# A change to a kernel

A Trainium2 kernel in raw Bass. Each change is traced through the code before it is run; then its result is given, and at the end why.

## The inputs

The reference program's inputs, by name, type and shape:

~~~text
x: float32 [4, 256, 256]
ctx_512: float32 [4, 256, 64]
g_xattn: float32 [1]
g_ffn: float32 [1]
L0_xattn_W_k: float32 [64, 64]
L0_xattn_b_k: float32 [64]
L0_xattn_ln_gamma: float32 [256]
L0_xattn_ln_beta: float32 [256]
L0_ffn_gate_w: float32 [256, 8]
L0_ffn_gate_b: float32 [8]
L0_ffn_w1: float32 [8, 256, 1024]
L0_ffn_b1: float32 [8, 1024]
L0_ffn_w2: float32 [8, 1024, 256]
L0_ffn_b2: float32 [8, 256]
~~~

## The kernel

This version passes the check below. Parts that the changes do not touch are left out, as marked.

~~~python
from contextlib import ExitStack
import numpy as np
import concourse.bass as bass
from concourse import mybir
ALU = mybir.AluOpType
ACT = mybir.ActivationFunctionType
F32 = mybir.dt.float32
F16 = mybir.dt.float16
BF16 = mybir.dt.bfloat16
I32 = mybir.dt.int32
U32 = mybir.dt.uint32
P = 128
X_SCALE = 2.0 ** 10
W_SCALE = 2.0 ** 10
H_SCALE = 2.0 ** 6
LN_EPS = 1e-5
SIM_EPS = 1e-6
def gated_block(nc, x, ctx_kv, g_xattn, g_ffn, w_k, b_k, ln_gamma, ln_beta,
                gate_w, gate_b, w1, b1, w2, b2, out):
    B, S, D = x.shape
    C = ctx_kv.shape[2]
    E, _, F = w1.shape
    N = B * S
    TT = N // P
    HB = S // P
    DC = D // P
    FC = F // P
    KTOP = 2
    JT = N // P
    MAXT = (KTOP * N + E * (P - 1)) // P
    PAD = P
    STG = 3
    CH = DC * F
    assert DC * F == FC * D and S == D and HB == 2 and DC == 2 and FC == 8 and E == 8
    xn_rows = nc.dram_tensor("xn_rows", (N + PAD, D), F32).ap()
    es = ExitStack()
    with es:
        def sb(name, shape, dt):
            return es.enter_context(nc.sbuf_tensor(name, shape, dt))
        def sem(name):
            return es.enter_context(nc.semaphore(name))
        bank = [es.enter_context(nc.psum_tensor(f"bank{i}", [P, 512], F32)) for i in range(8)]
# ... lines 43 to 47 left out
        ctx_sb = sb("ctx_sb", [P, TT, C], F32)
        shared = sb("shared", [P, N], F32)
        ctxT = shared[0:C + 1, :]
        atrow = shared[:, 0:N // 2].rearrange("p (t r) -> p t r", t=HB * KTOP)
        atcol = shared[:, N // 2:N].rearrange("p (t v c) -> p t v c", t=HB * KTOP, v=2)
        wk_sb = sb("wk_sb", [C, C], F32)
        wkT = sb("wkT", [C + 1, C], F32)
        kvT = sb("kvT", [C, N], F32)
# ... lines 56 to 66 left out
        b1_sb = sb("b1_sb", [P, E * FC], F32)
        gates = sb("gates", [P, 2], F32)
        gslot = sb("gslot", [P, 1], F32)
        ident = sb("ident", [P, P], F32)
        before = sb("before", [P, P], BF16)
# ... lines 72 to 102 left out
        rcf = sb("rcf", [P, TT, KTOP, 2], F32)
        tokm = sb("tokm", [P, TT], F32)
        entw = sb("entw", [P, TT, KTOP], F32)
        iota_r = sb("iota_r", [P, P], F32)
        iota_p = sb("iota_p", [P, 1], F32)
        padid = sb("padid", [P, E * JT], F32)
        ids = sb("ids", [P, E * JT], I32)
        wts = sb("wts", [P, E * JT], F32)
        cnti = sb("cnti", [1, E], I32)
        cntr = sb("cntr", [1, E], I32)
        ntile = sb("ntile", [1, E], I32)
        ntf = sb("ntf", [1, E], F32)
        zer8 = sb("zer8", [1, E], F32)
        cend = sb("cend", [1, E], F32)
        cendi = sb("cendi", [1, E], I32)
        giota = sb("giota", [1, MAXT + 2], F32)
        past = sb("past", [1, MAXT + 2, E], F32)
        pastn = sb("pastn", [1, MAXT + 2, E], F32)
        eg = sb("eg", [1, MAXT + 2], F32)
        sg = sb("sg", [1, MAXT + 2], F32)
        col1 = sb("col1", [1, MAXT + 2], F32)
        col2 = sb("col2", [1, MAXT + 2], F32)
        coli = sb("coli", [1, MAXT + 2], I32)
        egi = sb("egi", [1, MAXT + 2], I32)
        gidx = sb("gidx", [P, 1], I32)
        sidx = sb("sidx", [P, 1], I32)
        wcur = sb("wcur", [P, 1], F32)
# ... lines 130 to 137 left out
        ctx_in = sem("ctx_in")
# ... lines 139 to 141 left out
        consts = sem("consts")
        wk_t = sem("wk_t")
        wkT_ok = sem("wkT_ok")
        b1_t = sem("b1_t")
        b1_ok = sem("b1_ok")
        ctx_t = sem("ctx_t")
        ctxT_ok = sem("ctxT_ok")
        kv_mm = sem("kv_mm")
        kv_ok = sem("kv_ok")
        kvT_mm = sem("kvT_mm")
        kvT_ok = sem("kvT_ok")
        gate_in = sem("gate_in")
        ident_ok = sem("ident_ok")
        ones_row = sem("ones_row")
# ... lines 156 to 162 left out
        out_mm = sem("out_mm")
        outT_ok = sem("outT_ok")
# ... lines 165 to 178 left out
        mask_ok = sem("mask_ok")
        rank_mm = sem("rank_mm")
        slot_ok = sem("slot_ok")
        place_ok = sem("place_ok")
        place_mm = sem("place_mm")
        comb_ok = sem("comb_ok")
        comb_t = sem("comb_t")
# ... lines 186 to 191 left out
        plan_ok = sem("plan_ok")
        meta_ok = sem("meta_ok")
# ... lines 194 to 205 left out
        added = sem("added")
        ysb_free = sem("ysb_free")
        NSMALL = 5
        NCONST = 6
        STEPS = B + 2
        NW = 2 * E
        PEEL = 3
        EARLY = 4
        def w_dram(n):
            e, which = divmod(n, 2)
            src = w2 if which else w1
            return src[e].rearrange("(c p) n -> p c n", p=P)
        def w_stage(n, lo=0, hi=CH):
            return stage[:, n % STG, lo:hi]
        block = es.enter_context(nc.Block())
        @block.sync
        def _(sp):
            sp.dma_start(xs[:, 0:HB, :], x[0].rearrange("(h p) d -> p h d", p=P)).then_inc(x_in[0], 16)
            for b in range(1, B):
                sp.dma_start(xs[:, HB * b:HB * b + HB, :],
                             x[b].rearrange("(h p) d -> p h d", p=P)).then_inc(x_in[b], 16)
            sp.dma_start(gw[:, :, :], gate_w.rearrange("(c p) e -> p c e", p=P)).then_inc(gate_in, 16)
            sp.dma_start(gb[:, :], gate_b.partition_broadcast(P)).then_inc(gate_in, 16)
            sp.dma_start(b2_sb[:, :], b2).then_inc(gate_in, 16)
            def load_weights(n):
                if n >= STG:
                    sp.wait_ge(hi_ok, 4 * (n - STG + 1))
                    sp.wait_ge(lo_ok, 4 * (n - STG + 1))
                c = DC if n % 2 == 0 else FC
                sp.dma_start(w_stage(n).rearrange("p (c n) -> p c n", c=c), w_dram(n)).then_inc(w_in[n % STG], 16)
            for n in range(STG):
                load_weights(n)
            sp.wait_ge(consts, NCONST)
            sp.dma_start(xn_rows[N:N + PAD, :], zeros[:, :]).then_inc(pads_out, 16)
            sp.dma_start(out[N:N + PAD, :], zeros[:, :]).then_inc(pads_out, 16)
            for n in range(STG, NW):
                load_weights(n)
        @block.scalar
        def _(act):
            nc.scalar.preload_act_table(ACT.Exp)
            act.dma_start(ctx_sb[:, :, :], ctx_kv.rearrange("b (h p) c -> p (b h) c", p=P)).then_inc(ctx_in, 16)
            act.dma_start(wk_sb[:, :], w_k).then_inc(ctx_in, 16)
            act.dma_start(wkT[C:C + 1, :], b_k.unsqueeze(0)).then_inc(ctx_in, 16)
            act.dma_start(gates[:, 0:1], g_xattn.partition_broadcast(P)).then_inc(small_in, 16)
            act.dma_start(gates[:, 1:2], g_ffn.partition_broadcast(P)).then_inc(small_in, 16)
            act.dma_start(neggamma[:, :], ln_gamma.partition_broadcast(P)).then_inc(small_in, 16)
            act.dma_start(negbeta[:, :], ln_beta.partition_broadcast(P)).then_inc(small_in, 16)
            act.dma_start(b1_rows[:, :], b1.rearrange("e (c p) -> (e c) p", p=P)).then_inc(small_in, 16)
            act.wait_ge(wk_t, 1)
            nc.scalar.copy(wkT[0:C, :], bank[7][0:C, 0:C]).then_inc(wkT_ok, 1)
            for i in range(2):
                act.wait_ge(ctx_t, i + 1)
                nc.scalar.copy(ctxT[0:C, i * 512:i * 512 + 512], bank[i][0:C, :]).then_inc(ctxT_ok, 1)
            def kvT_copy(i):
                act.wait_ge(kvT_mm, i + 1)
                nc.scalar.copy(kvT[:, i * 512:i * 512 + 512], bank[5 - 2 * i][0:C, :]).then_inc(kvT_ok, 1)
            def x2T_copy(b):
                act.wait_ge(x2_t, b + 1)
                if b >= 1:
                    act.wait_ge(lg_mm, b)
                nc.scalar.copy(x2T[:, :, :].rearrange("p c s -> p (c s)"), bank[3][:, :]).then_inc(x2T_ok, 1)
            def normalise(b):
                act.wait_ge(rstd2_ok, b + 1)
                for h in range(HB):
                    i = HB * b + h
                    nc.scalar.activation(sim[:, b % 2, h, :], bank[4 + h][:, 0:S], ACT.Identity,
                                         bias=nmr[:, i:i + 1], scale=rstd[:, 1, i:i + 1]).then_inc(simn_ok, 1)
            def outT_copy(b):
                act.wait_ge(out_mm, b + 1)
                if b >= 1:
                    act.wait_ge(sim_mm, b)
                nc.scalar.mul(outT[:, :], bank[2][0:C, 0:S], float(D) ** -0.5).then_inc(outT_ok, 1)
            def exponentials(b):
                for h in range(HB):
                    i = HB * b + h
                    act.wait_ge(aff_ok, i + 1)
                    nc.scalar.activation(sim[:, b % 2, h, :], sim[:, b % 2, h, :], ACT.Exp,
                                         bias=negmax[:, i:i + 1], scale=-1.0,
                                         accum_out=esum[:, i:i + 1]).then_inc(exp_ok, 1)
            def second_exp(b):
                t = slice(HB * b, HB * b + HB)
                act.wait_ge(dif_ok, b + 1)
                nc.scalar.activation(e2[:, t], dif[:, t], ACT.Exp).then_inc(e2_ok, 1)
            def combT_copy(b):
                act.wait_ge(comb_t, b + 1)
                if b >= 1:
                    act.wait_ge(b2_mm, b)
                nc.scalar.copy(combT[:, :], bank[1][0:E, 0:HB * P]).then_inc(combT_ok, 1)
            def pT_copy(b):
                act.wait_ge(p_t, b + 1)
                if b >= 1:
                    act.wait_ge(out_mm, b)
                nc.scalar.copy(pT[:, :, :].rearrange("p c s -> p (c s)"), bank[0][:, :]).then_inc(pT_ok, 1)
            def high_part(n, q):
                if q == 0:
                    act.wait_ge(w_in[n % STG], 16 * (n // STG + 1))
                r = slice(q * CH // 4, (q + 1) * CH // 4)
                nc.scalar.activation(whi[:, n // 2, n % 2, r], w_stage(n)[:, r], ACT.Copy,
                                     scale=W_SCALE).then_inc(hi_ok, 1)
            def high_half(n):
                for q in range(4):
                    high_part(n, q)
            def store_normed(b):
                act.wait_ge(xn2_ok, HB * (b + 1))
                act.dma_start(xn_rows[b * S:b * S + S, :].rearrange("(h p) d -> p h d", p=P),
                              xn[:, HB * b:HB * b + HB, :]).then_inc(rows_out, 16)
            def store_residual(b):
                act.wait_ge(res_ok, b + 1)
                act.dma_start(out[b * S:b * S + S, :].rearrange("(h p) d -> p h d", p=P),
                              xs[:, HB * b:HB * b + HB, :]).then_inc(res_out, 16)
            def kv_copy(i):
                act.wait_ge(kv_mm, i + 1)
                nc.scalar.copy(kv[:, i * 4:i * 4 + 4, :].rearrange("p t c -> p (t c)"),
                               bank[4 + 2 * i][:, 0:4 * C]).then_inc(kv_ok, 1)
            kv_copy(0)
            pT_copy(0)
            kvT_copy(0)
            outT_copy(0)
            act.wait_ge(small_in, 16 * NSMALL)
            nc.scalar.activation(gates[:, :], gates[:, :], ACT.Tanh).then_inc(tanh_ok, 1)
            pT_copy(1)
            kvT_copy(1)
            kv_copy(1)
            act.wait_ge(b1_t, 1)
            nc.scalar.copy(b1_sb[:, :], bank[7][:, 0:E * FC]).then_inc(b1_ok, 1)
            high_half(0)
            for s in range(STEPS):
                if 0 <= s - 2 < B:
# ... lines 334 to 343 left out
                if s + 2 < B:
                    pT_copy(s + 2)
                if s == 0:
                    high_half(1)
                if s == 1:
                    high_half(2)
                if s == B:
                    combT_copy(0)
# ... lines 352 to 355 left out
            for b in range(1, B):
                store_residual(b)
            act.wait_ge(b1_ok, 1)
            act.wait_ge(plan_ok, 1)
            act.wait_ge(rows_out, 16 * B)
            nc.scalar.preload_act_table(ACT.Gelu_apprx_tanh)
            tile = act.alloc_register("act_tile")
            act.reg_mov(tile, 0)
            def token_high(n):
                act.wait_ge(xg_t, n)
                nc.scalar.activation(xhi[:, :, :].rearrange("p c t -> p (c t)"), bank[5][:, 0:D], ACT.Copy,
                                     scale=X_SCALE).then_inc(xhi_ok, 1)
# ... lines 368 to 401 left out
        def _(pool):
            pg = nc.gpsimd
            steps = [0]
            def link(ins):
                steps[0] += 1
                ins.then_inc(pool_step, 1)
                pool.wait_ge(pool_step, steps[0])
# ... lines 409 to 412 left out
            def deviation(k, b):
                t = slice(HB * b, HB * b + HB)
                return pg.tensor_tensor(rstd[:, k, t], veps[:, k, t], halfneg[:, 0:HB], ALU.pow)
            def normed(k, b):
                link(deviation(k, b))
                for i in range(HB * b, HB * b + HB):
                    ins = pg.tensor_scalar(xn[:, i, :], xs[:, i, :], mneg[:, k, i:i + 1], rstd[:, k, i:i + 1],
                                           ALU.add, ALU.mult)
                    ins.then_inc(xn1_ok if k == 0 else xn2_ok, 1)
# ... lines 422 to 425 left out
            pg.affine_select(out=before[:, :], in_=ones[:, :], compare_op=ALU.is_gt, fill=0.0, base=0,
                             pattern=[[1, P]], channel_multiplier=-1).then_inc(consts, 1)
            pg.memset(zeros[:, :], 0.0).then_inc(consts, 1)
            pg.iota(iota_e[:, :], [[1, E]], base=0, channel_multiplier=0,
                    allow_small_or_imprecise_dtypes=True).then_inc(consts, 1)
            pg.iota(giota[:, :], [[1, MAXT + 2]], base=0, channel_multiplier=0,
                    allow_small_or_imprecise_dtypes=True).then_inc(consts, 1)
            pg.iota(iota_r[:, :], [[1, P]], base=0, channel_multiplier=0,
                    allow_small_or_imprecise_dtypes=True).then_inc(consts, 1)
            pg.iota(iota_p[:, :], [[0, 1]], base=0, channel_multiplier=1,
                    allow_small_or_imprecise_dtypes=True).then_inc(consts, 1)
            link(pg.iota(tokm[:, :], [[P, TT]], base=-N, channel_multiplier=1,
                         allow_small_or_imprecise_dtypes=True))
            def place(b):
                pool.wait_ge(slot_ok, b + 1)
                if b == 0:
                    pool.wait_ge(kvT_mm, 2)
                    pool.wait_ge(kv_mm, 2)
                else:
                    pool.wait_ge(place_mm, b)
                for h in range(HB):
                    i = HB * b + h
                    for k in range(KTOP):
                        t = h * KTOP + k
                        pg.tensor_scalar(atrow[:, t, :], iota_r[:, :], rcf[:, i, k, 0:1], None, ALU.is_equal)
                        pg.tensor_scalar(atcol[:, t, 0, :], iota_r[:, 0:E * JT], rcf[:, i, k, 1:2],
                                         tokm[:, i:i + 1], ALU.is_equal, ALU.mult)
                        pg.tensor_scalar(atcol[:, t, 1, :], iota_r[:, 0:E * JT], rcf[:, i, k, 1:2],
                                         entw[:, i, k:k + 1], ALU.is_equal, ALU.mult).then_inc(place_ok, 1)
            def token_weights(b):
                t = slice(HB * b, HB * b + HB)
                link(pg.tensor_tensor(wmask[:, t, :, :].rearrange("p h k e -> p (h k) e"),
                                      mask[:, t, :, :].rearrange("p h k e -> p (h k) e"),
                                      wk2[:, t, :].rearrange("p h k -> p (h k)").unsqueeze(2).broadcast_to(
                                          [P, HB * KTOP, E]), ALU.mult))
                pg.tensor_tensor(comb[:, t, :], wmask[:, t, 0, :], wmask[:, t, 1, :], ALU.add).then_inc(comb_ok, 1)
            for s in range(STEPS):
                if s < B:
                    t = slice(HB * s, HB * s + HB)
                    pool.wait_ge(mv2_ok, s + 1)
                    link(deviation(1, s))
                    pg.tensor_tensor(nmr[:, t], mneg[:, 1, t], rstd[:, 1, t], ALU.mult).then_inc(rstd2_ok, 1)
                if 0 <= s - 1 < B:
                    pool.wait_ge(mv3_ok, s)
                    pool.wait_ge(p_t, s)
                    normed(2, s - 1)
                if 0 <= s - 2 < B:
                    place(s - 2)
                    token_weights(s - 2)
            pool.wait_ge(pads_out, 32)
            pool.wait_ge(rows_out, 16 * B)
            pool.wait_ge(plan_ok, 1)
            pool.wait_ge(meta_ok, 1)
            total = pool.value_load(cendi[0:1, E - 1:E], min_val=16, max_val=MAXT)
            def gather(g, first=False):
                col = pool.value_load(coli[0:1, bass.ds(g, 1)], min_val=0, max_val=E * JT - 1)
                if not first:
                    pool.wait_ge(xg_t, g)
                pg.tensor_copy(gidx[:, :], ids[:, bass.ds(col, 1)]
                               ).then_inc(gidx_ok, 1)
                pool.wait_ge(gidx_ok, 1)
                pool.indirect_dma_start(
                    out=xg[:, :], out_offset=None, in_=xn_rows,
                    in_offset=bass.IndirectOffsetOnAxis(gidx[:, :].bitcast(U32), 0)).then_inc(xg_in, 16)
                pool.sem_clear(gidx_ok)
            def add_rows(g, first=False):
                col = pool.value_load(coli[0:1, bass.ds(g, 1)], min_val=0, max_val=E * JT - 1)
                if not first:
# ... lines 494 to 516 left out
        def _(dve):
            v = nc.vector
            steps = [0]
            def link(ins):
                steps[0] += 1
                ins.then_inc(dve_step, 1)
                dve.wait_ge(dve_step, steps[0])
            def mark(ins):
                steps[0] += 1
                ins.then_inc(dve_step, 1)
            v.memset(ctxT[C:C + 1, :], 1.0).then_inc(ones_row, 1)
            mark(v.memset(zer8[:, :], 0.0))
            def tiles(b):
                return range(HB * b, HB * b + HB)
            def aggregate(k, b, eps, ready):
                t = slice(HB * b, HB * b + HB)
                dve.wait_ge(dve_step, steps[0])
                for i in tiles(b):
                    mark(v.bn_aggr(mv[:, k, i, :], st[:, k, i, :]))
                dve.wait_ge(dve_step, steps[0])
                mark(v.tensor_scalar(mneg[:, k, t], mv[:, k, t, 0], -1.0, None, ALU.mult))
                v.tensor_scalar(veps[:, k, t], mv[:, k, t, 1], eps, None, ALU.add).then_inc(ready, 1)
            def input_stats(b):
                dve.wait_ge(x_in[b], 16)
                for i in tiles(b):
                    mark(v.bn_stats(st[:, 0, i, :], xs[:, i, :]))
                aggregate(0, b, LN_EPS, mv1_ok)
            def sim_stats(b):
                for h in range(HB):
                    dve.wait_ge(sim_mm, HB * b + h + 1)
                    mark(v.bn_stats(st[:, 1, HB * b + h, :], bank[4 + h][:, 0:S]))
                aggregate(1, b, SIM_EPS, mv2_ok)
            def affine(b):
                dve.wait_ge(simn_ok, HB * (b + 1))
                link(v.tensor_tensor(sim[:, b % 2, :, :], sim[:, b % 2, :, :],
                                     neggamma[:, :].unsqueeze(1).broadcast_to([P, HB, S]), ALU.mult))
                for h in range(HB):
                    i = HB * b + h
                    v.tensor_tensor_reduce(sim[:, b % 2, h, :], sim[:, b % 2, h, :], negbeta[:, :], 1.0, 3.0e38,
                                           ALU.add, ALU.min, negmax[:, i:i + 1]).then_inc(aff_ok, 1)
            def residual(b):
                t = slice(HB * b, HB * b + HB)
                dve.wait_ge(exp_ok, HB * (b + 1))
                link(v.reciprocal(rsum[:, t], esum[:, t]))
                link(v.tensor_scalar(coef[:, t], rsum[:, t], gates[:, 0:1], None, ALU.mult))
                for h in range(HB):
                    i = HB * b + h
                    mark(v.scalar_tensor_tensor(out=xs[:, i, :], in0=sim[:, b % 2, h, :], scalar=coef[:, i:i + 1],
                                                in1=xs[:, i, :], op0=ALU.mult, op1=ALU.add))
                dve.wait_ge(dve_step, steps[0])
                for i in tiles(b):
                    mark(v.bn_stats(st[:, 2, i, :], xs[:, i, :]))
                aggregate(2, b, LN_EPS, mv3_ok)
            def top_two(b):
                t = slice(HB * b, HB * b + HB)
                dve.wait_ge(lg_mm, b + 1)
                link(v.tensor_tensor(lg[:, t, :], bank[6][:, 0:HB * E].rearrange("p (h e) -> p h e", h=HB),
                                     gb[:, :].unsqueeze(1).broadcast_to([P, HB, E]), ALU.add))
                for i in tiles(b):
                    mark(v.max(mx[:, i, :], lg[:, i, :]))
                dve.wait_ge(dve_step, steps[0])
                v.tensor_tensor(dif[:, t], mx[:, t, 1], mx[:, t, 0], ALU.subtract).then_inc(dif_ok, 1)
                for i in tiles(b):
                    mark(v.max_index(ix[:, i, :], mx[:, i, :], lg[:, i, :]))
                dve.wait_ge(dve_step, steps[0])
                link(v.tensor_copy(ixf[:, t, :], ix[:, t, 0:KTOP]))
                link(v.tensor_tensor(mask[:, t, :, :].rearrange("p h k e -> p (h k) e"),
                                     iota_e[:, :].unsqueeze(1).broadcast_to([P, HB * KTOP, E]),
                                     ixf[:, t, :].rearrange("p h k -> p (h k)").unsqueeze(2).broadcast_to(
                                         [P, HB * KTOP, E]), ALU.is_equal))
                v.tensor_tensor(mcount[:, t, :], mask[:, t, 0, :], mask[:, t, 1, :], ALU.add).then_inc(mask_ok, 1)
            def weights(b):
                t = slice(HB * b, HB * b + HB)
                dve.wait_ge(e2_ok, b + 1)
                link(v.tensor_scalar(den[:, t], e2[:, t], 1.0, None, ALU.add))
                link(v.reciprocal(wk2[:, t, 0], den[:, t]))
                link(v.tensor_tensor(wk2[:, t, 1], e2[:, t], wk2[:, t, 0], ALU.mult))
                mark(v.tensor_scalar(entw[:, t, :], wk2[:, t, :], gslot[:, 0:1], None, ALU.mult))
            def slots(b):
                t = slice(HB * b, HB * b + HB)
                dve.wait_ge(rank_mm, b + 1)
                link(v.tensor_tensor(rmask[:, t, :, :],
                                     bank[6][:, 32:32 + HB * E].rearrange("p (h e) -> p h e", h=HB).unsqueeze(2).broadcast_to(
                                         [P, HB, KTOP, E]),
                                     mask[:, t, :, :], ALU.mult))
                with nc.allow_low_precision(reason="whole numbers below 1024"):
                    link(v.tensor_reduce(ranki[:, t, :], rmask[:, t, :, :], mybir.AxisListType.X, ALU.add))
                mark(v.tensor_scalar(rc[:, t, :, 0], ranki[:, t, :], P - 1, None, ALU.bitwise_and))
                link(v.tensor_scalar(rhigh[:, t, :], ranki[:, t, :], 7, None, ALU.logical_shift_right))
                link(v.scalar_tensor_tensor(out=rc[:, t, :, 1], in0=ix[:, t, 0:KTOP].bitcast(I32), scalar=3,
                                            in1=rhigh[:, t, :], op0=ALU.logical_shift_left, op1=ALU.bitwise_or))
                v.tensor_copy(rcf[:, t, :, :], rc[:, t, :, :]).then_inc(slot_ok, 1)
            def bias_out(b):
                t = slice(HB * b, HB * b + HB)
                dve.wait_ge(b2_mm, b + 1)
                v.scalar_tensor_tensor(out=xs[:, t, :].rearrange("p h d -> p (h d)"), in0=bank[1][:, :],
                                       scalar=gates[:, 1:2], in1=xs[:, t, :].rearrange("p h d -> p (h d)"),
                                       op0=ALU.mult, op1=ALU.add).then_inc(res_ok, 1)
            def low_part(n, q):
                if q == 0:
                    dve.wait_ge(w_in[n % STG], 16 * (n // STG + 1))
                r = slice(q * CH // 4, (q + 1) * CH // 4)
                dve.wait_ge(hi_ok, 4 * n + q + 1)
                v.scalar_tensor_tensor(out=wlo[:, n // 2, n % 2, r], in0=w_stage(n)[:, r], scalar=W_SCALE,
                                       in1=whi[:, n // 2, n % 2, r], op0=ALU.mult,
                                       op1=ALU.subtract).then_inc(lo_ok, 1)
            for b in range(B):
                input_stats(b)
# ... lines 625 to 627 left out
            def low_half(n):
                for q in range(4):
                    low_part(n, q)
            for s in range(STEPS):
# ... lines 632 to 638 left out
                    low_half(0)
                if s == STEPS - 1:
                    bias_out(0)
                    low_half(2)
                if 0 <= s - 2 < B:
                    top_two(s - 2)
                if 0 <= s - 1 < B:
                    residual(s - 1)
                if s == STEPS - 2:
                    low_half(1)
                if 0 <= s - 2 < B:
                    weights(s - 2)
                    slots(s - 2)
            link(v.tensor_copy(cnti[:, :], bank[6][0:1, 64:64 + E]))
            link(v.tensor_scalar(cntr[:, :], cnti[:, :], P - 1, None, ALU.add))
            link(v.tensor_scalar(ntile[:, :], cntr[:, :], 7, None, ALU.logical_shift_right))
            link(v.tensor_copy(ntf[:, :], ntile[:, :]))
            link(v.tensor_tensor_scan(cend[:, :], ntf[:, :], zer8[:, :], 0.0, ALU.add, ALU.add))
            mark(v.tensor_copy(cendi[:, :], cend[:, :]))
            link(v.tensor_tensor(past[:, :, :], cend[:, :].unsqueeze(1).broadcast_to([1, MAXT + 2, E]),
                                 giota[:, :].unsqueeze(2).broadcast_to([1, MAXT + 2, E]), ALU.is_le))
            mark(v.tensor_tensor(pastn[:, :, :], past[:, :, :], ntf[:, :].unsqueeze(1).broadcast_to([1, MAXT + 2, E]),
                                 ALU.mult))
            link(v.tensor_reduce(eg[:, :], past[:, :, :], mybir.AxisListType.X, ALU.add))
            mark(v.tensor_scalar(egi[:, :], eg[:, :], float(FC), None, ALU.mult))
            link(v.tensor_reduce(sg[:, :], pastn[:, :, :], mybir.AxisListType.X, ALU.add))
            link(v.tensor_tensor(col1[:, :], giota[:, :], sg[:, :], ALU.subtract))
            link(v.scalar_tensor_tensor(out=col2[:, :], in0=eg[:, :], scalar=float(JT), in1=col1[:, :],
                                        op0=ALU.mult, op1=ALU.add))
            v.tensor_scalar(coli[:, :], col2[:, :], float(E * JT - 1), None, ALU.min).then_inc(plan_ok, 1)
            dve.wait_ge(place_mm, B)
            link(v.tensor_scalar(padid[:, :], bank[7][:, 0:E * JT], 0.0, iota_p[:, 0:1], ALU.is_equal, ALU.mult))
            v.tensor_copy(wts[:, :], bank[7][:, E * JT:2 * E * JT])
            v.scalar_tensor_tensor(out=ids[:, :], in0=bank[7][:, 0:E * JT], scalar=float(N), in1=padid[:, :],
                                   op0=ALU.add, op1=ALU.add).then_inc(meta_ok, 1)
            def token_low(n):
                dve.wait_ge(xhi_ok, n)
                v.scalar_tensor_tensor(out=xlo[:, :, :].rearrange("p c t -> p (c t)"), in0=bank[5][:, 0:D],
                                       scalar=X_SCALE, in1=xhi[:, :, :].rearrange("p c t -> p (c t)"),
                                       op0=ALU.mult, op1=ALU.subtract).then_inc(xlo_ok, 1)
            def expert_tile(chunk):
                g = dve.snap(tile, min_val=0, max_val=MAXT - 1)
                for q in range(FC // 2):
                    f = slice(2 * q, 2 * q + 2)
                    dve.wait_ge(act_ok, g * FC + 2 * q + 2)
                    v.tensor_scalar(hhi[:, f, :], hact[:, f, :], H_SCALE, None, ALU.mult).then_inc(hhi_ok, 1)
                    dve.wait_ge(hhi_ok, g * 4 + q + 1)
                    v.scalar_tensor_tensor(out=hlo[:, f, :], in0=hact[:, f, :], scalar=H_SCALE,
                                           in1=hhi[:, f, :], op0=ALU.mult, op1=ALU.subtract).then_inc(hsplit_ok, 1)
                token_low(g + 2)
                if chunk is not None:
                    for q in range(4):
                        low_part(chunk, q)
                dve.reg_add(tile, tile, 1)
            for b in range(1, B):
                bias_out(b)
            low_half(EARLY - 1)
            tile = dve.alloc_register("dve_tile")
            dve.reg_mov(tile, 0)
            token_low(1)
# ... lines 699 to 714 left out
        def _(pe):
            pe.wait_ge(ident_ok, 1)
            pe.wait_ge(ctx_in, 48)
            pe.transpose(bank[7][0:C, 0:C], wk_sb[:, :], ident[0:C, 0:C]).then_inc(wk_t, 1)
            for i in range(TT):
                t = pe.transpose(bank[i // 4][0:C, i % 4 * P:i % 4 * P + P], ctx_sb[:, i, :], ident[:, :])
                if i % 4 == 3:
                    t.then_inc(ctx_t, 1)
            pe.wait_ge(wkT_ok, 1)
            pe.wait_ge(ones_row, 1)
            def keys(i):
                pe.wait_ge(ctxT_ok, i + 1)
                pe.matmul(bank[5 - 2 * i][0:C, :], wkT[:, :], ctxT[:, i * 512:i * 512 + 512],
                          start=True, stop=True).then_inc(kvT_mm, 1)
            def values(i):
                pe.wait_ge(ctxT_ok, i + 1)
                for t in range(4):
                    m = pe.matmul(bank[4 + 2 * i][:, t * C:t * C + C], ctxT[:, (4 * i + t) * P:(4 * i + t + 1) * P],
                                  wkT[:, :], start=True, stop=True)
                m.then_inc(kv_mm, 1)
            def transpose_p(b):
                pe.wait_ge(xn1_ok, HB * (b + 1))
                if b == 0:
                    pe.wait_ge(ctxT_ok, 1)
                else:
                    pe.wait_ge(pT_ok, b)
                for h in range(HB):
                    for c in range(DC):
                        t = pe.transpose(bank[0][:, c * S + h * P:c * S + h * P + P],
                                         xn[:, HB * b + h, c * P:c * P + P], ident[:, :])
                t.then_inc(p_t, 1)
            def attend(b):
                pe.wait_ge(pT_ok, b + 1)
                pe.wait_ge(kv_ok, 1 + b // 2)
                if b >= 1:
                    pe.wait_ge(outT_ok, b)
                for c in range(DC):
                    m = pe.matmul(bank[2][0:C, 0:S], kv[:, HB * b + c, :], pT[:, c, :],
                                  start=(c == 0), stop=(c == DC - 1))
                m.then_inc(out_mm, 1)
            def similarities(b):
                pe.wait_ge(outT_ok, b + 1)
                pe.wait_ge(kvT_ok, 1 + b // 2)
                if b >= 1:
                    pe.wait_ge(simn_ok, HB * b)
                for h in range(HB):
                    pe.matmul(bank[4 + h][:, 0:S], outT[:, h * P:h * P + P], kvT[:, b * S:b * S + S],
                              start=True, stop=True).then_inc(sim_mm, 1)
            def logits(b):
                pe.wait_ge(xn2_ok, HB * (b + 1))
                if b == 0:
                    pe.wait_ge(kvT_ok, 2)
                    pe.wait_ge(gate_in, 48)
                else:
                    pe.wait_ge(x2T_ok, b)
                for h in range(HB):
                    for c in range(DC):
                        t = pe.transpose(bank[3][:, c * S + h * P:c * S + h * P + P],
                                         xn[:, HB * b + h, c * P:c * P + P], ident[:, :])
                t.then_inc(x2_t, 1)
                pe.wait_ge(x2T_ok, b + 1)
                if b == 0:
                    pe.wait_ge(kv_ok, 2)
                else:
                    pe.wait_ge(slot_ok, b)
                for h in range(HB):
                    for c in range(DC):
                        m = pe.matmul(bank[6][:, h * E:h * E + E], x2T[:, c, h * P:h * P + P], gw[:, c, :],
                                      start=(c == 0), stop=(c == DC - 1))
                m.then_inc(lg_mm, 1)
            def ranks(b):
                pe.wait_ge(mask_ok, b + 1)
                if b == 0:
                    pe.wait_ge(consts, NCONST)
                for h in range(HB):
                    i = HB * b + h
                    o = bank[6][:, 32 + h * E:32 + h * E + E]
                    m = pe.matmul(o, before[:, :], mcount[:, i, :], start=True, stop=(i == 0))
                    for k in range(i):
                        m = pe.matmul(o, ones[:, :], mcount[:, k, :], start=False, stop=(k == i - 1))
                if b == B - 1:
                    for k in range(TT):
                        m = pe.matmul(bank[6][:, 64:64 + E], ones[:, :], mcount[:, k, :],
                                      start=(k == 0), stop=(k == TT - 1))
                m.then_inc(rank_mm, 1)
            def place(b):
                pe.wait_ge(place_ok, HB * KTOP * (b + 1))
                if b == 0:
                    pe.wait_ge(b1_ok, 1)
                for t in range(HB * KTOP):
                    m = pe.matmul(bank[7][:, 0:2 * E * JT], atrow[:, t, :], atcol[:, t, :, :],
                                  start=(b == 0 and t == 0), stop=(b == B - 1 and t == HB * KTOP - 1))
                m.then_inc(place_mm, 1)
            def bias_rows(b):
                pe.wait_ge(comb_ok, b + 1)
                pe.wait_ge(ctxT_ok, 2)
                if b >= 1:
                    pe.wait_ge(res_ok, b)
                for h in range(HB):
                    t = pe.transpose(bank[1][0:E, h * P:h * P + P], comb[:, HB * b + h, :], ident[:, :])
                t.then_inc(comb_t, 1)
                pe.wait_ge(combT_ok, b + 1)
                for h in range(HB):
                    m = pe.matmul(bank[1][:, h * D:h * D + D], combT[:, h * P:h * P + P], b2_sb[:, :],
                                  start=True, stop=True)
                m.then_inc(b2_mm, 1)
            values(0)
            transpose_p(0)
            keys(0)
            attend(0)
            keys(1)
            similarities(0)
            transpose_p(1)
            values(1)
            pe.wait_ge(small_in, 16 * NSMALL)
            pe.transpose(bank[7][:, 0:E * FC], b1_rows[:, :], ident[0:E * FC, 0:E * FC]).then_inc(b1_t, 1)
            attend(1)
            for s in range(STEPS):
                if 0 <= s - 2 < B:
                    logits(s - 2)
                if 0 <= s - 3 < B:
                    place(s - 3)
                if s == STEPS - 1:
                    bias_rows(1)
                if 0 <= s - 2 < B:
                    ranks(s - 2)
                if s == B:
                    bias_rows(0)
                if s + 1 < B:
                    similarities(s + 1)
                if s + 2 < B:
                    transpose_p(s + 2)
                    attend(s + 2)
            place(B - 1)
            for b in range(2, B):
                bias_rows(b)
            pe.wait_ge(plan_ok, 1)
            tile = pe.alloc_register("pe_tile")
            pe.reg_mov(tile, 0)
            def transpose_tokens(n):
                pe.wait_ge(xg_in, n * 16)
                for c in range(DC):
                    t = pe.transpose(bank[5][:, c * P:c * P + P], xg[:, c * P:c * P + P], ident[:, :])
                t.then_inc(xg_t, 1)
# ... lines 859 to 899 left out
_INS = ['x', 'ctx_512', 'g_xattn', 'g_ffn', 'L0_xattn_W_k', 'L0_xattn_b_k', 'L0_xattn_ln_gamma', 'L0_xattn_ln_beta',
        'L0_ffn_gate_w', 'L0_ffn_gate_b', 'L0_ffn_w1', 'L0_ffn_b1', 'L0_ffn_w2', 'L0_ffn_b2']
def kernel(**inputs):
# ... lines 903 to 908 left out
    for name in _INS:
        a = _np.ascontiguousarray(inputs[name])
        arrays[f"in_{name}"] = a
        args.append(nc.dram_tensor(f"in_{name}", a.shape, _mybir.dt.from_np(a.dtype), kind="ExternalInput").ap())
    B, S, D = inputs['x'].shape
    out = nc.dram_tensor("out_rows", (B * S + 128, D), _mybir.dt.float32, kind="ExternalOutput").ap()
# ... lines 915 to 918 left out
~~~

## The check

Each version is built for the chip and then run in the instruction-level simulator with its race detector on. The run must end, and the outputs must be finite and agree with the reference within bounds. A version can fail by a data race, a semaphore race, a deadlock, NaN or inf, wrong values, a read of memory that it has not written, or a refusal by the build. The simulator fills memory that was never written with NaN and refuses most reads of bytes that still belong to an earlier tile. The race detector takes semaphore waits and drains, with what follows from them, as order. Queue order serves between TensorE's matmuls and transposes, except in the row-tile case below; on another engine it does not order a compute instruction's write after an earlier compute instruction's read, whatever the distance. It also counts as data races, when nothing orders them, two engines on one PSUM bank and 32-partition quadrant, reads included; two matmuls from different row tiles of one tiling mode into one bank and quadrant; and two Pool instructions in which different Q7 cores both read or both write the same 16 partitions, the cores being counted from each operand's start partition. A wait on an engine's compute instruction covers its earlier compute instructions. Most reads of SBUF or PSUM bytes last written under another tensor's name are refused, padding included.

## Change 1, to the kernel above

~~~diff
--- before.py
+++ after.py
@@ -108,9 +108,9 @@
         padid = sb("padid", [P, E * JT], F32)
         ids = sb("ids", [P, E * JT], I32)
         wts = sb("wts", [P, E * JT], F32)
-        cnti = sb("cnti", [1, E], I32)
         cntr = sb("cntr", [1, E], I32)
         ntile = sb("ntile", [1, E], I32)
+        ngap = sb("ngap", [1, E], F32)
         ntf = sb("ntf", [1, E], F32)
         zer8 = sb("zer8", [1, E], F32)
         cend = sb("cend", [1, E], F32)
@@ -118,12 +118,9 @@
         giota = sb("giota", [1, MAXT + 2], F32)
         past = sb("past", [1, MAXT + 2, E], F32)
         pastn = sb("pastn", [1, MAXT + 2, E], F32)
-        eg = sb("eg", [1, MAXT + 2], F32)
         sg = sb("sg", [1, MAXT + 2], F32)
         col1 = sb("col1", [1, MAXT + 2], F32)
-        col2 = sb("col2", [1, MAXT + 2], F32)
         coli = sb("coli", [1, MAXT + 2], I32)
-        egi = sb("egi", [1, MAXT + 2], I32)
         gidx = sb("gidx", [P, 1], I32)
         sidx = sb("sidx", [P, 1], I32)
         wcur = sb("wcur", [P, 1], F32)
@@ -179,7 +176,8 @@
         mask_ok = sem("mask_ok")
         rank_mm = sem("rank_mm")
         slot_ok = sem("slot_ok")
-        place_ok = sem("place_ok")
+        atrow_ok = sem("atrow_ok")
+        atcol_ok = sem("atcol_ok")
         place_mm = sem("place_mm")
         comb_ok = sem("comb_ok")
         comb_t = sem("comb_t")
@@ -206,7 +204,8 @@
         added = sem("added")
         ysb_free = sem("ysb_free")
         NSMALL = 5
-        NCONST = 6
+        KEYS = [(0, S, 5), (S, S, 3), (2 * S, 2 * S, 1)]
+        NCONST = 7
         STEPS = B + 2
         NW = 2 * E
         PEEL = 3
@@ -243,9 +242,9 @@
         @block.scalar
         def _(act):
             nc.scalar.preload_act_table(ACT.Exp)
-            act.dma_start(ctx_sb[:, :, :], ctx_kv.rearrange("b (h p) c -> p (b h) c", p=P)).then_inc(ctx_in, 16)
             act.dma_start(wk_sb[:, :], w_k).then_inc(ctx_in, 16)
             act.dma_start(wkT[C:C + 1, :], b_k.unsqueeze(0)).then_inc(ctx_in, 16)
+            act.dma_start(ctx_sb[:, :, :], ctx_kv.rearrange("b (h p) c -> p (b h) c", p=P)).then_inc(ctx_in, 16)
             act.dma_start(gates[:, 0:1], g_xattn.partition_broadcast(P)).then_inc(small_in, 16)
             act.dma_start(gates[:, 1:2], g_ffn.partition_broadcast(P)).then_inc(small_in, 16)
             act.dma_start(neggamma[:, :], ln_gamma.partition_broadcast(P)).then_inc(small_in, 16)
@@ -253,12 +252,13 @@
             act.dma_start(b1_rows[:, :], b1.rearrange("e (c p) -> (e c) p", p=P)).then_inc(small_in, 16)
             act.wait_ge(wk_t, 1)
             nc.scalar.copy(wkT[0:C, :], bank[7][0:C, 0:C]).then_inc(wkT_ok, 1)
-            for i in range(2):
+            def ctxT_copy(i):
                 act.wait_ge(ctx_t, i + 1)
-                nc.scalar.copy(ctxT[0:C, i * 512:i * 512 + 512], bank[i][0:C, :]).then_inc(ctxT_ok, 1)
+                nc.scalar.copy(ctxT[0:C, i * 512:i * 512 + 512], bank[1 + 5 * i][0:C, :]).then_inc(ctxT_ok, 1)
             def kvT_copy(i):
                 act.wait_ge(kvT_mm, i + 1)
-                nc.scalar.copy(kvT[:, i * 512:i * 512 + 512], bank[5 - 2 * i][0:C, :]).then_inc(kvT_ok, 1)
+                at, n, o = KEYS[i]
+                nc.scalar.copy(kvT[:, at:at + n], bank[o][0:C, 0:n]).then_inc(kvT_ok, 1)
             def x2T_copy(b):
                 act.wait_ge(x2_t, b + 1)
                 if b >= 1:
@@ -317,17 +317,16 @@
                 act.wait_ge(kv_mm, i + 1)
                 nc.scalar.copy(kv[:, i * 4:i * 4 + 4, :].rearrange("p t c -> p (t c)"),
                                bank[4 + 2 * i][:, 0:4 * C]).then_inc(kv_ok, 1)
+            ctxT_copy(0)
+            pT_copy(0)
             kv_copy(0)
-            pT_copy(0)
             kvT_copy(0)
             outT_copy(0)
+            ctxT_copy(1)
             act.wait_ge(small_in, 16 * NSMALL)
             nc.scalar.activation(gates[:, :], gates[:, :], ACT.Tanh).then_inc(tanh_ok, 1)
             pT_copy(1)
             kvT_copy(1)
-            kv_copy(1)
-            act.wait_ge(b1_t, 1)
-            nc.scalar.copy(b1_sb[:, :], bank[7][:, 0:E * FC]).then_inc(b1_ok, 1)
             high_half(0)
             for s in range(STEPS):
                 if 0 <= s - 2 < B:
@@ -344,8 +343,13 @@
                 if s + 2 < B:
                     pT_copy(s + 2)
                 if s == 0:
+                    kvT_copy(2)
+                    kv_copy(1)
+                    act.wait_ge(b1_t, 1)
+                    nc.scalar.copy(b1_sb[:, :], bank[7][:, 0:E * FC]).then_inc(b1_ok, 1)
+                if s == 2:
                     high_half(1)
-                if s == 1:
+                if s == 3:
                     high_half(2)
                 if s == B:
                     combT_copy(0)
@@ -434,26 +438,22 @@
                     allow_small_or_imprecise_dtypes=True).then_inc(consts, 1)
             pg.iota(iota_p[:, :], [[0, 1]], base=0, channel_multiplier=1,
                     allow_small_or_imprecise_dtypes=True).then_inc(consts, 1)
-            link(pg.iota(tokm[:, :], [[P, TT]], base=-N, channel_multiplier=1,
-                         allow_small_or_imprecise_dtypes=True))
-            def place(b):
+            pg.iota(tokm[:, :], [[P, TT]], base=-N, channel_multiplier=1,
+                    allow_small_or_imprecise_dtypes=True).then_inc(consts, 1)
+            def place_rows(b):
                 pool.wait_ge(slot_ok, b + 1)
                 if b == 0:
-                    pool.wait_ge(kvT_mm, 2)
+                    pool.wait_ge(kvT_mm, 3)
                     pool.wait_ge(kv_mm, 2)
                 else:
                     pool.wait_ge(place_mm, b)
                 for h in range(HB):
-                    i = HB * b + h
                     for k in range(KTOP):
-                        t = h * KTOP + k
-                        pg.tensor_scalar(atrow[:, t, :], iota_r[:, :], rcf[:, i, k, 0:1], None, ALU.is_equal)
-                        pg.tensor_scalar(atcol[:, t, 0, :], iota_r[:, 0:E * JT], rcf[:, i, k, 1:2],
-                                         tokm[:, i:i + 1], ALU.is_equal, ALU.mult)
-                        pg.tensor_scalar(atcol[:, t, 1, :], iota_r[:, 0:E * JT], rcf[:, i, k, 1:2],
-                                         entw[:, i, k:k + 1], ALU.is_equal, ALU.mult).then_inc(place_ok, 1)
+                        pg.tensor_scalar(atrow[:, h * KTOP + k, :], iota_r[:, :], rcf[:, HB * b + h, k, 0:1], None,
+                                         ALU.is_equal).then_inc(atrow_ok, 1)
             def token_weights(b):
                 t = slice(HB * b, HB * b + HB)
+                pool.wait_ge(slot_ok, b + 1)
                 link(pg.tensor_tensor(wmask[:, t, :, :].rearrange("p h k e -> p (h k) e"),
                                       mask[:, t, :, :].rearrange("p h k e -> p (h k) e"),
                                       wk2[:, t, :].rearrange("p h k -> p (h k)").unsqueeze(2).broadcast_to(
@@ -470,16 +470,18 @@
                     pool.wait_ge(p_t, s)
                     normed(2, s - 1)
                 if 0 <= s - 2 < B:
-                    place(s - 2)
+                    if s - 2 < B - 1:
+                        place_rows(s - 2)
                     token_weights(s - 2)
             pool.wait_ge(pads_out, 32)
             pool.wait_ge(rows_out, 16 * B)
             pool.wait_ge(plan_ok, 1)
-            pool.wait_ge(meta_ok, 1)
             total = pool.value_load(cendi[0:1, E - 1:E], min_val=16, max_val=MAXT)
             def gather(g, first=False):
                 col = pool.value_load(coli[0:1, bass.ds(g, 1)], min_val=0, max_val=E * JT - 1)
-                if not first:
+                if first:
+                    pool.wait_ge(meta_ok, 1)
+                else:
                     pool.wait_ge(xg_t, g)
                 pg.tensor_copy(gidx[:, :], ids[:, bass.ds(col, 1)]
                                ).then_inc(gidx_ok, 1)
@@ -606,6 +608,26 @@
                 link(v.scalar_tensor_tensor(out=rc[:, t, :, 1], in0=ix[:, t, 0:KTOP].bitcast(I32), scalar=3,
                                             in1=rhigh[:, t, :], op0=ALU.logical_shift_left, op1=ALU.bitwise_or))
                 v.tensor_copy(rcf[:, t, :, :], rc[:, t, :, :]).then_inc(slot_ok, 1)
+            def place_columns(b):
+                dve.wait_ge(slot_ok, b + 1)
+                if b == 0:
+                    dve.wait_ge(kvT_mm, 3)
+                    dve.wait_ge(kv_mm, 2)
+                else:
+                    dve.wait_ge(place_mm, b)
+                if b == B - 1:
+                    for h in range(HB):
+                        for k in range(KTOP):
+                            v.tensor_scalar(atrow[:, h * KTOP + k, :], iota_r[:, :], rcf[:, HB * b + h, k, 0:1],
+                                            None, ALU.is_equal).then_inc(atrow_ok, 1)
+                for h in range(HB):
+                    i = HB * b + h
+                    for k in range(KTOP):
+                        t = h * KTOP + k
+                        v.tensor_scalar(atcol[:, t, 0, :], iota_r[:, 0:E * JT], rcf[:, i, k, 1:2],
+                                        tokm[:, i:i + 1], ALU.is_equal, ALU.mult).then_inc(atcol_ok, 1)
+                        v.tensor_scalar(atcol[:, t, 1, :], iota_r[:, 0:E * JT], rcf[:, i, k, 1:2],
+                                        entw[:, i, k:k + 1], ALU.is_equal, ALU.mult).then_inc(atcol_ok, 1)
             def bias_out(b):
                 t = slice(HB * b, HB * b + HB)
                 dve.wait_ge(b2_mm, b + 1)
@@ -639,33 +661,30 @@
                     low_half(0)
                 if s == STEPS - 1:
                     bias_out(0)
-                    low_half(2)
+                    low_half(1)
                 if 0 <= s - 2 < B:
                     top_two(s - 2)
                 if 0 <= s - 1 < B:
                     residual(s - 1)
-                if s == STEPS - 2:
-                    low_half(1)
                 if 0 <= s - 2 < B:
                     weights(s - 2)
                     slots(s - 2)
-            link(v.tensor_copy(cnti[:, :], bank[6][0:1, 64:64 + E]))
-            link(v.tensor_scalar(cntr[:, :], cnti[:, :], P - 1, None, ALU.add))
+                    place_columns(s - 2)
+            bias_out(1)
+            link(v.tensor_scalar(cntr[:, :], bank[6][0:1, 64:64 + E], float(P - 1), None, ALU.add))
             link(v.tensor_scalar(ntile[:, :], cntr[:, :], 7, None, ALU.logical_shift_right))
             link(v.tensor_copy(ntf[:, :], ntile[:, :]))
+            mark(v.tensor_scalar(ngap[:, :], ntf[:, :], -1.0, float(JT), ALU.mult, ALU.add))
             link(v.tensor_tensor_scan(cend[:, :], ntf[:, :], zer8[:, :], 0.0, ALU.add, ALU.add))
             mark(v.tensor_copy(cendi[:, :], cend[:, :]))
             link(v.tensor_tensor(past[:, :, :], cend[:, :].unsqueeze(1).broadcast_to([1, MAXT + 2, E]),
                                  giota[:, :].unsqueeze(2).broadcast_to([1, MAXT + 2, E]), ALU.is_le))
-            mark(v.tensor_tensor(pastn[:, :, :], past[:, :, :], ntf[:, :].unsqueeze(1).broadcast_to([1, MAXT + 2, E]),
+            link(v.tensor_tensor(pastn[:, :, :], past[:, :, :], ngap[:, :].unsqueeze(1).broadcast_to([1, MAXT + 2, E]),
                                  ALU.mult))
-            link(v.tensor_reduce(eg[:, :], past[:, :, :], mybir.AxisListType.X, ALU.add))
-            mark(v.tensor_scalar(egi[:, :], eg[:, :], float(FC), None, ALU.mult))
             link(v.tensor_reduce(sg[:, :], pastn[:, :, :], mybir.AxisListType.X, ALU.add))
-            link(v.tensor_tensor(col1[:, :], giota[:, :], sg[:, :], ALU.subtract))
-            link(v.scalar_tensor_tensor(out=col2[:, :], in0=eg[:, :], scalar=float(JT), in1=col1[:, :],
-                                        op0=ALU.mult, op1=ALU.add))
-            v.tensor_scalar(coli[:, :], col2[:, :], float(E * JT - 1), None, ALU.min).then_inc(plan_ok, 1)
+            link(v.tensor_tensor(col1[:, :], giota[:, :], sg[:, :], ALU.add))
+            v.tensor_scalar(coli[:, :], col1[:, :], float(E * JT - 1), None, ALU.min).then_inc(plan_ok, 1)
+            bias_out(2)
             dve.wait_ge(place_mm, B)
             link(v.tensor_scalar(padid[:, :], bank[7][:, 0:E * JT], 0.0, iota_p[:, 0:1], ALU.is_equal, ALU.mult))
             v.tensor_copy(wts[:, :], bank[7][:, E * JT:2 * E * JT])
@@ -690,9 +709,9 @@
                     for q in range(4):
                         low_part(chunk, q)
                 dve.reg_add(tile, tile, 1)
-            for b in range(1, B):
-                bias_out(b)
-            low_half(EARLY - 1)
+            bias_out(3)
+            low_half(2)
+            low_half(3)
             tile = dve.alloc_register("dve_tile")
             dve.reg_mov(tile, 0)
             token_low(1)
@@ -716,15 +735,14 @@
             pe.wait_ge(ident_ok, 1)
             pe.wait_ge(ctx_in, 48)
             pe.transpose(bank[7][0:C, 0:C], wk_sb[:, :], ident[0:C, 0:C]).then_inc(wk_t, 1)
-            for i in range(TT):
-                t = pe.transpose(bank[i // 4][0:C, i % 4 * P:i % 4 * P + P], ctx_sb[:, i, :], ident[:, :])
-                if i % 4 == 3:
-                    t.then_inc(ctx_t, 1)
-            pe.wait_ge(wkT_ok, 1)
-            pe.wait_ge(ones_row, 1)
+            def context(i):
+                for t in range(4):
+                    m = pe.transpose(bank[1 + 5 * i][0:C, t * P:t * P + P], ctx_sb[:, 4 * i + t, :], ident[:, :])
+                m.then_inc(ctx_t, 1)
             def keys(i):
-                pe.wait_ge(ctxT_ok, i + 1)
-                pe.matmul(bank[5 - 2 * i][0:C, :], wkT[:, :], ctxT[:, i * 512:i * 512 + 512],
+                at, n, o = KEYS[i]
+                pe.wait_ge(ctxT_ok, 1 + i // 2)
+                pe.matmul(bank[o][0:C, 0:n], wkT[:, :], ctxT[:, at:at + n],
                           start=True, stop=True).then_inc(kvT_mm, 1)
             def values(i):
                 pe.wait_ge(ctxT_ok, i + 1)
@@ -734,9 +752,7 @@
                 m.then_inc(kv_mm, 1)
             def transpose_p(b):
                 pe.wait_ge(xn1_ok, HB * (b + 1))
-                if b == 0:
-                    pe.wait_ge(ctxT_ok, 1)
-                else:
+                if b >= 1:
                     pe.wait_ge(pT_ok, b)
                 for h in range(HB):
                     for c in range(DC):
@@ -754,7 +770,7 @@
                 m.then_inc(out_mm, 1)
             def similarities(b):
                 pe.wait_ge(outT_ok, b + 1)
-                pe.wait_ge(kvT_ok, 1 + b // 2)
+                pe.wait_ge(kvT_ok, min(b, 2) + 1)
                 if b >= 1:
                     pe.wait_ge(simn_ok, HB * b)
                 for h in range(HB):
@@ -798,7 +814,8 @@
                                       start=(k == 0), stop=(k == TT - 1))
                 m.then_inc(rank_mm, 1)
             def place(b):
-                pe.wait_ge(place_ok, HB * KTOP * (b + 1))
+                pe.wait_ge(atrow_ok, HB * KTOP * (b + 1))
+                pe.wait_ge(atcol_ok, 2 * HB * KTOP * (b + 1))
                 if b == 0:
                     pe.wait_ge(b1_ok, 1)
                 for t in range(HB * KTOP):
@@ -807,7 +824,6 @@
                 m.then_inc(place_mm, 1)
             def bias_rows(b):
                 pe.wait_ge(comb_ok, b + 1)
-                pe.wait_ge(ctxT_ok, 2)
                 if b >= 1:
                     pe.wait_ge(res_ok, b)
                 for h in range(HB):
@@ -818,26 +834,32 @@
                     m = pe.matmul(bank[1][:, h * D:h * D + D], combT[:, h * P:h * P + P], b2_sb[:, :],
                                   start=True, stop=True)
                 m.then_inc(b2_mm, 1)
+            context(0)
+            transpose_p(0)
+            pe.wait_ge(wkT_ok, 1)
+            pe.wait_ge(ones_row, 1)
             values(0)
-            transpose_p(0)
             keys(0)
             attend(0)
-            keys(1)
+            context(1)
             similarities(0)
             transpose_p(1)
+            keys(1)
+            attend(1)
+            keys(2)
             values(1)
             pe.wait_ge(small_in, 16 * NSMALL)
             pe.transpose(bank[7][:, 0:E * FC], b1_rows[:, :], ident[0:E * FC, 0:E * FC]).then_inc(b1_t, 1)
-            attend(1)
             for s in range(STEPS):
                 if 0 <= s - 2 < B:
                     logits(s - 2)
                 if 0 <= s - 3 < B:
                     place(s - 3)
+                if 0 <= s - 2 < B:
+                    ranks(s - 2)
                 if s == STEPS - 1:
                     bias_rows(1)
-                if 0 <= s - 2 < B:
-                    ranks(s - 2)
+                    bias_rows(2)
                 if s == B:
                     bias_rows(0)
                 if s + 1 < B:
@@ -846,8 +868,7 @@
                     transpose_p(s + 2)
                     attend(s + 2)
             place(B - 1)
-            for b in range(2, B):
-                bias_rows(b)
+            bias_rows(B - 1)
             pe.wait_ge(plan_ok, 1)
             tile = pe.alloc_register("pe_tile")
             pe.reg_mov(tile, 0)
~~~

### Trace

**Step 1. The diff in order.**
- Buffers: `cnti`, `eg`, `col2`, `egi` go; `ngap` [1, E] F32 arrives.
- Semaphores: `place_ok` becomes `atrow_ok` and `atcol_ok`; `NCONST` is 7; `KEYS` gives column, width and bank (0,256,5), (256,256,3), (512,512,1).
- ACT: the ctx DMA comes third; `ctxT_copy` reads banks 1 and 6; `kvT_copy` follows `KEYS`; `kvT_copy(2)`, `kv_copy(1)` and the b1 copy move to s=0; `high_half(1)` and `(2)` move to s=2 and s=3.
- Pool: `tokm` increments `consts`; `place_rows` writes `atrow` for b=0..2; `token_weights` waits on `slot_ok`; the `meta_ok` wait moves into the first gather.
- DVE: `place_columns` writes `atcol`, and `atrow` at b=3; low halves and `bias_out` are reordered; the plan uses `ngap`.
- PE: `context` is split in two, there are three `keys`, prologue order changes, `ranks` precedes `bias_rows(1)`, and `bias_rows(2)` enters the loop.

**Step 2. Sizes.** B=4, TT=8, N=1024, STEPS=6. The removed rows exceed the one 32-byte `ngap` row. The semaphore count grows by one.

**Step 3. Prologue, bank by bank.** Does a PE write meet an ACT read?
- Bank 1: `context(0)` writes, and `ctxT_copy(0)` reads. `keys(2)` rewrites it after `ctxT_ok` >= 2, which covers that read.
- Bank 0: `transpose_p(0)` is now its first user, so the dropped `ctxT_ok` wait guards nothing here.
- Bank 4: `values(0)`, then `kv_copy(0)`. `attend(0)` waits `kv_ok` >= 1 before `similarities(0)` writes.
- Bank 5: `keys(0)`, then `kvT_copy(0)`. `similarities(0)` waits `kvT_ok` >= 1.
- Bank 6: `context(1)`, read by `ctxT_copy(1)`. `values(1)` waits `ctxT_ok` >= 2. Then `logits(0)` waits `kv_ok` >= 2.
- Bank 3: `keys(1)`. `logits(0)` waits `kvT_ok` >= 2.
- Bank 7: the b1 transpose follows PE's `wkT_ok` wait, and `place(0)` waits `b1_ok`.

`bias_rows` lost its `ctxT_ok` >= 2 wait on bank 1. The last early read there is now `kvT_copy(2)`. PE waits `kvT_ok` >= 3 in `similarities(2)` at s=1, before `bias_rows(0)` at s=4. That line closes the bank.

**Step 4. Do the keys cover what is read?** `keys(1)` reads ctxT columns 256..511, within copy 0, so `1 + 1 // 2` = 1 suffices. `keys(2)` needs copy 1 and waits 2. `similarities(b)` waits 1, 2, 3, 3 for columns from 0, 256, 512 and 768. Matches.

**Step 5. Can the ACT and PE prologues block each other?** ACT runs ctxT 0, pT 0, kv 0, kvT 0, outT 0, ctxT 1, tanh, pT 1, kvT 1. PE supplies context 0, p 0, values 0, keys 0, attend 0, context 1, similarities 0, p 1, keys 1, attend 1, keys 2, values 1, b1. Each ACT wait but tanh's (on `small_in`) names a PE instruction whose own waits on ACT precede it in ACT's list: `attend(0)` needs pT 0 and kv 0; `transpose_p(1)` follows `similarities(0)`, which needs outT 0 and kvT 0. `attend(1)` needs pT 1.

At s=0, `attend(2)` waits `kv_ok` >= 2, and ACT reaches `kv_copy(1)` after `pT_copy(2)`. That copy needs `transpose_p(2)`, which PE issues before `attend(2)`. `similarities(1)` ahead of it needs outT 1 and normalise 0; those ACT calls are in left-out lines, unaltered. No cycle appears in the printed part.

**Step 6. Input order and `ones_row`.** PE waits `ctx_in` >= 48, all three DMAs, so DMA order is irrelevant. `wkT_ok` and `ones_row` are both waited on before `values(0)`, the first user.

**Step 7. `tokm` without its link.** DVE now reads `tokm` and `iota_r`. Who orders that? `ranks(0)` on PE has `pe.wait_ge(consts, NCONST)`, now 7, and six increments plus `tokm` are printed. `rank_mm` follows, `slots(0)` waits on it, and `place_columns(0)` comes after. Pool's read of `iota_r` follows `slot_ok`, so it is ordered by the same chain.

**Step 8. The overlay `shared`.** Do new DVE writes hit a live ctxT? For b=0 both engines wait `kvT_mm` >= 3 and `kv_mm` >= 2, covering all key and value matmuls; ACT's copies and DVE's ones row precede those through `ctxT_ok` and `ones_row`. `atrow` is columns 0..511 and `atcol` 512..1023, disjoint. The tensor name stays `shared`.

At b=1, DVE waits `place_mm` >= 1. At b=3, DVE writes `atrow` after `place_mm` >= 3; `place(2)` had waited `atrow_ok` >= 12, so Pool's 12 writes and PE's reads are done.

**Step 9. Two engines increment `atrow_ok`.** Could a wait be met by the wrong increment? Pool gives 4, 8, 12. DVE's four come only after `place_mm` >= 3, hence after the wait for 12. The wait for 16 needs all. `atcol_ok` is DVE alone: 2×4 per b, waits 8, 16, 24, 32. No ambiguity.

**Step 10. DVE read-after-write.** The Trainium skill's VectorE page warns that its DRAIN does not make a dependent read safe. `rcf` is guarded by `dve.wait_ge(slot_ok, b + 1)`. `entw` is marked in `weights`, and later `link` waits in `slots` cover it. The two pointer scalars are both F32, and that page requires them to have the same dtype.

**Step 11. Pool's `token_weights`.** `mask` and `wk2` precede `slot_ok` on DVE, and the wait was added. At b=3 Pool touches no `shared` bytes.

**Step 12. The tail.** PE s=5: `logits(3)`, `place(2)`, `ranks(3)`, `bias_rows(1)`, `bias_rows(2)`. DVE s=5: `bias_out(0)` needs `b2_mm` 1 from s=4, then `low_half(1)`, `top_two(3)`, `weights(3)` with `e2_ok` 4, `slots(3)` with `rank_mm` 4, `place_columns(3)` with `place_mm` 3, and after the loop `bias_out(1)`. `bias_rows(2)` waits `res_ok` 2, which that gives. DVE then finishes the plan and `bias_out(2)`, needing `b2_mm` 3. `place(3)` needs `atcol_ok` 32, already issued. `bias_rows(3)` needs `res_ok` 3. The later `combT_copy` calls are in left-out lines, before the ACT tail. The chain advances.

**Step 13. Weight halves.** `lo_ok` still rises in order 0, 1, 2, 3. `load_weights(3)` needs only chunk 0; `low_half(3)` then gets its data. `high_half(3)` is unseen.

**Step 14. Plan arithmetic.** The old value was count·8 + g − Σntile. The new one sums past·(8 − ntile) and adds g: identical. `ngap` is marked before the scan's `link`, so its reader is ordered. `sg` now waits for a linked `pastn`. `cntr` takes an exact whole number from PSUM plus 127 into int32; VectorE may read PSUM, with one tensor input.

**Step 15. `meta_ok` moved.** `cendi` and `coli` precede `plan_ok`. `ids` is first read in gather, after `meta_ok` when `first` is set. The calls are left out. PE's token work waits on `xg_in`, after DVE's bank 7 reads.

**Step 16. Removed names.** No printed line still uses `cnti`, `eg`, `col2`, `egi` or `place_ok`; left-out expert lines cannot be checked for `egi`.

**Step 17. Weighing.** No printed line yields a race, cycle or wrong value. The riskiest access is DVE's write of `atrow` at b=3, into bytes Pool wrote and PE read; `dve.wait_ge(place_mm, b)` closes it. The remaining doubt is the left-out lines. The forecast is a pass.

Verdict before the run: it passes the check (chance of passing: 86 in 100).

### Result

The version passed the check.

## Why change 1 passed

A near version failed with a data race:

~~~text
PsumBankConflict: PSUM bank conflict (core 0): Activation READ(bank2) and the earlier PE WRITE(bank2) both use PSUM bank 2, partitions 0-31, and nothing orders them: the earlier instruction is PE instruction #20 and engine Activation is only synchronized with PE instructions through #16.
Prior Instruction I-4367 :  PE Matmult out=[dt.float32@bank2_set+384:[[512, 64], [1, 128]]] in=[dt.float32@ident_set:[[128, 128], [1, 128]], dt.float32@ctx_sb_set+448:[[512, 128], [1, 64]]] start_tensor_calc=True stop_tensor_calc=True is_transpose=True tile_size=(128, 64) tile_position=(0, 0)  update:S[ctx_t]++1
[cut]
~~~

From that version to this one:

~~~diff
--- before.py
+++ after.py
@@ -255,5 +255,5 @@
             def ctxT_copy(i):
                 act.wait_ge(ctx_t, i + 1)
-                nc.scalar.copy(ctxT[0:C, i * 512:i * 512 + 512], bank[1 + i][0:C, :]).then_inc(ctxT_ok, 1)
+                nc.scalar.copy(ctxT[0:C, i * 512:i * 512 + 512], bank[1 + 5 * i][0:C, :]).then_inc(ctxT_ok, 1)
             def kvT_copy(i):
                 act.wait_ge(kvT_mm, i + 1)
@@ -454,4 +454,5 @@
             def token_weights(b):
                 t = slice(HB * b, HB * b + HB)
+                pool.wait_ge(slot_ok, b + 1)
                 link(pg.tensor_tensor(wmask[:, t, :, :].rearrange("p h k e -> p (h k) e"),
                                       mask[:, t, :, :].rearrange("p h k e -> p (h k) e"),
@@ -737,5 +738,5 @@
             def context(i):
                 for t in range(4):
-                    m = pe.transpose(bank[1 + i][0:C, t * P:t * P + P], ctx_sb[:, 4 * i + t, :], ident[:, :])
+                    m = pe.transpose(bank[1 + 5 * i][0:C, t * P:t * P + P], ctx_sb[:, 4 * i + t, :], ident[:, :])
                 m.then_inc(ctx_t, 1)
             def keys(i):
~~~

The fragile spot is `context(1)`, which now sits on PE between `attend(0)` and `similarities(0)`. `attend(0)` has just written bank 2, and ACT's `outT_copy(0)` reads it after `out_mm`. PE does not wait for that read until `pe.wait_ge(outT_ok, b + 1)` in `similarities(0)`, after `context(1)`.

With `bank[1 + i]` the second context group went to bank 2. The message's PE #20 is its last transpose: output offset 384 is t=3, and `ctx_sb` offset 448 is 7·64, tile 7. Counting PE instructions gives 1 + 4 + 4 + 4 + 1 + 2 = 16 up to the end of `attend(0)`, exactly where ACT is synchronized, so the read is likely `outT_copy(0)`.

`bank[1 + 5 * i]`, in both `context` and `ctxT_copy`, sends the group to bank 6. No earlier printed instruction uses that bank. `ctxT_copy(1)` waits `ctx_t` 2, `values(1)` rewrites the bank after `ctxT_ok` 2, and `logits(0)` after `kv_ok` 2.

The rule, two engines on one bank and quadrant with nothing ordering them, comes from the message; the Trainium skill's PSUM page also calls it a hardware error. In the kernel before the change, context transposes used banks 0 and 1, ahead of all bank 2 traffic.

The trace in hindsight. Step 3 comes nearest to deciding it: it places `context(1)` in bank 6 and gives the waits before each reuse. It does not ask whether an earlier reader still holds that bank, and its list omits bank 2, where the near version broke. The last step names the `atrow` write at b=3 as riskiest; that access is ordered by `place_mm` >= 3, but the near run broke elsewhere.

Steps 5, 12, 13, 15 and 16 leaned on left-out lines: other ACT calls, the later `combT_copy` calls, `high_half(3)`, the gather calls and any expert use of `egi`. The pass settles those for the simulator. It settles nothing about a run on the chip.

To carry over. When a PE write to a PSUM bank is moved later in the queue, list every other engine's still-pending read of the target bank at the new position and find the wait that PE has already passed for it.
